# Splitting the per-step tail input into double-buffered factor loads and a resident transposed copy of x, with finer-grained reload waits on the sync queue

A Trainium2 kernel in raw Bass, reviewed for correctness before it was run.

## The reference

~~~python
import numpy as np
import jax
import jax.numpy as jnp
def _softmax(x, axis=-1):
    return jax.nn.softmax(x, axis=axis)
def _gelu(x):
    return jax.nn.gelu(x, approximate=True)
def _silu(x):
    return jax.nn.silu(x)
def _sigmoid(x):
    return jax.nn.sigmoid(x)
def _layernorm(x, axis=-1, eps=1e-05):
    m = jnp.mean(x, axis=axis, keepdims=True)
    v = jnp.var(x, axis=axis, keepdims=True)
    return (x - m) / jnp.sqrt(v + eps)
def _scatter_add(tgt, idx, src, axis=0):
    return tgt.at[idx].add(src)
def _segment_sum(src, seg, n):
    return jax.ops.segment_sum(src, seg, n)
kernel_name = 'mk_rec_standalone_d1_rec_r8_8dce69'
def setup_inputs(seed: int=0):
    np.random.seed(seed)
    _w = jnp.asarray
    def _rec_inputs():
        import jax
        import jax.numpy as jnp
        _rk = jax.random.key(seed)
        r_inputs = -0.000520686 + 1.00062 * jax.random.normal(jax.random.fold_in(_rk, 1), (512, 32, 32), jnp.float32)
        return r_inputs
    r_inputs = _rec_inputs()
    def _L0_rec_setup():
        import jax, jax.numpy as jnp
        import numpy as np
        B, N, K = (256, 32, 32)
        CIN_SIZE = [128, 128]
        key = jax.random.key(seed)
        k1, k2, k3 = jax.random.split(key, 3)
        inputs = jax.random.normal(k1, (B, N, K), dtype=jnp.float32)
        W0 = jax.random.normal(k2, (N * N, CIN_SIZE[0]), dtype=jnp.float32) * 0.04
        W1 = jax.random.normal(k3, (N * CIN_SIZE[0], CIN_SIZE[1]), dtype=jnp.float32) * 0.02
        return {'inputs': inputs, 'W0': W0, 'W1': W1}
    _L0_rec_all = _L0_rec_setup()
    _L0_rec_in = {k: v for k, v in _L0_rec_all.items() if k in ('W0', 'W1')}
    del _L0_rec_all
    return {'r_inputs': r_inputs, 'L0_rec_W0': _L0_rec_in['W0'], 'L0_rec_W1': _L0_rec_in['W1']}
def reference(r_inputs, L0_rec_W0, L0_rec_W1):
    import jax
    import jax.numpy as jnp
    def _L0_rec_ref(inputs, W0, W1):
        import jax, jax.numpy as jnp
        import numpy as np
        B, N, K = (256, 32, 32)
        CIN_SIZE = [128, 128]
        b, n, k = inputs.shape
        x = inputs
        res = []
        for W in (W0, W1):
            prev = x.shape[1]
            z = jnp.einsum('bhd,bmd->bhmd', inputs, x).reshape(b, n * prev, k)
            x = jnp.einsum('bpd,pj->bjd', z, W)
            res.append(x)
        out = jnp.sum(jnp.concatenate(res, axis=1), axis=-1)
        return out
    y = _L0_rec_ref(r_inputs, L0_rec_W0, L0_rec_W1)
    return y
_drawn_inputs = setup_inputs
def setup_inputs(seed=0):
    import zlib
    import numpy as np
    out = dict(_drawn_inputs(seed))
    spreads = {}
    factors = {}
    for name, (base, spread) in spreads.items():
        noise = np.random.default_rng([zlib.crc32(name.encode()), seed]).standard_normal(out[name].shape)
        drawn = base * np.exp(spread * noise) if base else spread * noise
        out[name] = jnp.asarray(drawn.astype(out[name].dtype))
    for name, factor in factors.items():
        out[name] = (out[name] * factor).astype(out[name].dtype)
    return out
~~~

## The kernel before

This version passed the check below.

~~~python
from contextlib import ExitStack
import concourse.bass as bass
from concourse import mybir
F32 = mybir.dt.float32
F32R = mybir.dt.float32r
ALU = mybir.AluOpType
ACT = mybir.ActivationFunctionType
P = 128
BATCH, FIELDS, DIMS = 512, 32, 32
J = 128
LANES = P // FIELDS
GROUP_B = P // DIMS
STEP_GROUPS = 4
STEP_B = GROUP_B * STEP_GROUPS
STEP_COLS = STEP_B * DIMS
STEPS = BATCH // STEP_B
CHUNK_B = P
CHUNK_STEPS = CHUNK_B // STEP_B
CHUNKS = BATCH // CHUNK_B
PAIRS = CHUNK_STEPS // 2
VIEW_START = [0, 12, 1, 0]
VIEW_STEP = [0, 1, 2, 2]
VIEWS = len(VIEW_START)
TILE_VIEWS = [(0, 1), (0, 2), (0, 3), (1, 2)]
TILES = len(TILE_VIEWS)
DIAGONAL = 2
TABLE_ROWS = FIELDS + max(a + s * (LANES - 1) for a, s in zip(VIEW_START, VIEW_STEP))
SPLIT_TILES = 3
HALVES = 2
TERMS = 4
LAST_PAIRS = FIELDS // 2
LAST_ROWS = TERMS * LAST_PAIRS
LAST_COLS = STEP_COLS // HALVES
GCOLS = (FIELDS + 1) * GROUP_B
TAIL_COLS = 2 * LAST_COLS + P
W1_LOADS = 4
def field_of(view, r, lane):
    return (r + VIEW_START[view] + lane * VIEW_STEP[view]) % FIELDS
def cin_kernel(nc, x_table, x_tail, w0_upper, w0_lower, w0_last, signs, w1, out):
    with ExitStack() as ctx:
        def sb(name, shape, dt=F32):
            return ctx.enter_context(nc.sbuf_tensor(name, shape, dt))
        def sem(name):
            return ctx.enter_context(nc.semaphore(name))
        views = [sb(f"views{p}", [P, VIEWS, STEP_COLS]) for p in range(2)]
        tail = [sb(f"tail{p}", [P, TAIL_COLS]) for p in range(2)]
        z = [sb(f"z{p}", [P, TILES, STEP_COLS]) for p in range(2)]
        z_high = [sb(f"z_high{p}", [P, SPLIT_TILES, STEP_COLS], F32R) for p in range(2)]
        z_low = [sb(f"z_low{p}", [P, SPLIT_TILES, STEP_COLS], F32R) for p in range(2)]
        z_last = [sb(f"z_last{p}", [P, LAST_COLS]) for p in range(2)]
        z_last_high = [sb(f"z_last_high{p}", [P, LAST_COLS], F32R) for p in range(2)]
        z_last_terms = [sb(f"z_last_terms{p}", [P, LAST_COLS], F32R) for p in range(2)]
        xblock = [sb(f"xblock{p}", [P, STEP_GROUPS, FIELDS + 1, GROUP_B]) for p in range(2)]
        x1_sb = sb("x1_sb", [P, STEP_COLS])
        x1_turned = sb("x1_turned", [P, STEP_GROUPS, J])
        g_sb = sb("g_sb", [P, FIELDS + 1, CHUNK_B])
        out_sb = sb("out_sb", [P, 2 * J])
        w0_sb = sb("w0_sb", [P, TILES, J])
        w0_lower_sb = sb("w0_lower_sb", [P, TILES, J])
        w0_high = sb("w0_high", [P, SPLIT_TILES, J], F32R)
        w0_low = sb("w0_low", [P, SPLIT_TILES, J], F32R)
        w0_last_sb = sb("w0_last_sb", [P, 2, J])
        w0_last_sum = sb("w0_last_sum", [P, J])
        w0_last_high = sb("w0_last_high", [P, J], F32R)
        w0_last_terms = sb("w0_last_terms", [P, HALVES, J], F32R)
        signs_sb = sb("signs_sb", [P, 2])
        w1_sb = sb("w1_sb", [P, FIELDS, J])
        ident = sb("ident", [P, P])
        x1_ps = [ctx.enter_context(nc.psum_tensor(f"x1_ps{p}", [P, STEP_COLS], F32)) for p in range(2)]
        turned_ps = ctx.enter_context(nc.psum_tensor("turned_ps", [P, STEP_GROUPS, J], F32))
        g_ps = [ctx.enter_context(nc.psum_tensor(f"g_ps{k}", [P, 512], F32)) for k in range(2)]
        out_ps = ctx.enter_context(nc.psum_tensor("out_ps", [P, 512], F32))
        views_loaded = [[sem(f"view{v}_loaded{p}") for v in range(VIEWS)] for p in range(2)]
        tail_loaded = [sem(f"tail_loaded{p}") for p in range(2)]
        w0_loaded = sem("w0_loaded")
        w1_loaded = sem("w1_loaded")
        w0_cleared = sem("w0_cleared")
        w0_folded = sem("w0_folded")
        w0_highs = sem("w0_highs")
        w0_lows = sem("w0_lows")
        constants_made = sem("constants_made")
        z_made = sem("z_made")
        z_highs = sem("z_highs")
        z_lows = sem("z_lows")
        xblock_made = sem("xblock_made")
        z_whole_used = sem("z_whole_used")
        x1_done = sem("x1_done")
        x1_copied = sem("x1_copied")
        x1_was_turned = sem("x1_was_turned")
        turned_copied = sem("turned_copied")
        g_done = sem("g_done")
        g_copied = sem("g_copied")
        out_done = sem("out_done")
        out_copied = sem("out_copied")
        out_stored = sem("out_stored")
        sp_turns = sem("sp_turns")
        pool_turns = sem("pool_turns")
        Z_OPS = 4
        PARTS = 3
        CONSTANTS = 1 + 2 + 1 + 2 * GROUP_B
        W0_FILLS = 2
        W0_LOADS = 1 + 2 + (LANES - 1) + 2
        block = ctx.enter_context(nc.Block())
        @block.sync
        def _(sp):
            def load_step(step, column, p):
                for v in range(VIEWS):
                    rows = bass.AP(x_table.tensor, x_table.offset + VIEW_START[v] * BATCH * DIMS + column,
                                   [[BATCH * DIMS, FIELDS], [VIEW_STEP[v] * BATCH * DIMS, LANES], [1, STEP_COLS]])
                    sp.dma_start(views[p][:, v, :], rows).then_inc(views_loaded[p][v], 16)
                sp.dma_start(tail[p][:, :], x_tail[step, :, :]).then_inc(tail_loaded[p], 16)
            for p in range(2):
                load_step(p, p * STEP_COLS, p)
            with sp.Fori(1, STEPS // 2) as i:
                for p in range(2):
                    step = i * 2 + p
                    column = step * STEP_COLS
                    sp.wait_ge(z_made, (step - 1) * Z_OPS).then_inc(sp_turns, 1)
                    sp.wait_ge(xblock_made, (step - 1) * GROUP_B).then_inc(sp_turns, 1)
                    load_step(step, column, p)
        @block.gpsimd
        def _(pool):
            pool.memset(w0_lower_sb[:, DIAGONAL, :], 0.0).then_inc(w0_cleared, 1)
            pool.memset(w0_last_terms[:, :, :].bitcast(F32), 0.0).then_inc(w0_cleared, 1)
            pool.memset(ident[:, :], 0.0).then_inc(constants_made, 1)
            for p in range(2):
                pool.memset(xblock[p][:, :, :, :], 0.0).then_inc(constants_made, 1)
            pool.wait_ge(constants_made, 3)
            pool.affine_select(out=ident[:, :], in_=ident[:, :], compare_op=ALU.not_equal, fill=1.0,
                               base=0, pattern=[[-1, P]], channel_multiplier=1).then_inc(constants_made, 1)
            for p in range(2):
                for b in range(GROUP_B):
                    pool.wait_ge(constants_made, 4 + p * GROUP_B + b)
                    pool.memset(xblock[p][b * DIMS:(b + 1) * DIMS, :, FIELDS, b:b + 1], 1.0)\
                        .then_inc(constants_made, 1)
            def block_diagonal(step, p, i, first):
                pool.wait_ge(tail_loaded[p], i * 16 + 16).then_inc(pool_turns, 1)
                if not first:
                    pool.wait_ge(g_done, (step - 1) * 2).then_inc(pool_turns, 1)
                else:
                    pool.wait_ge(constants_made, CONSTANTS)
                for b in range(GROUP_B):
                    rows = slice(b * DIMS, (b + 1) * DIMS)
                    if not first or p or b:
                        pool.wait_ge(xblock_made, step * GROUP_B + b).then_inc(pool_turns, 1)
                    pool.tensor_copy(xblock[p][rows, :, 0:FIELDS, b],
                                     tail[p][rows, 2 * LAST_COLS:].rearrange("p (g h) -> p g h", g=STEP_GROUPS))\
                        .then_inc(xblock_made, 1)
            for p in range(2):
                block_diagonal(p, p, 0, True)
            with pool.Fori(1, STEPS // 2) as i:
                for p in range(2):
                    block_diagonal(i * 2 + p, p, i, False)
        @block.vector
        def _(dve):
            def products(step, p, i, first):
                loaded = (i + 1) * 16
                for v in range(3):
                    dve.wait_ge(views_loaded[p][v], loaded)
                dve.tensor_tensor(z[p][:, 0:2, :], views[p][:, 0:1, :].broadcast_to([P, 2, STEP_COLS]),
                                  views[p][:, 1:3, :], ALU.mult).then_inc(z_made, 1)
                dve.wait_ge(views_loaded[p][3], loaded)
                dve.tensor_tensor(z[p][:, 2, :], views[p][:, 0, :], views[p][:, 3, :], ALU.mult).then_inc(z_made, 1)
                if not first:
                    dve.wait_ge(z_whole_used, step - 1)
                dve.tensor_tensor(z[p][:, 3, :], views[p][:, 1, :], views[p][:, 2, :], ALU.mult).then_inc(z_made, 1)
                dve.wait_ge(tail_loaded[p], loaded)
                dve.tensor_tensor(z_last[p][:, :], tail[p][:, 0:LAST_COLS], tail[p][:, LAST_COLS:2 * LAST_COLS],
                                  ALU.mult).then_inc(z_made, 1)
            def lows(step, p):
                for part, tiles in enumerate((slice(0, 2), slice(2, 3))):
                    dve.wait_ge(z_highs, step * PARTS + part + 1)
                    dve.tensor_tensor(z_low[p][:, tiles, :], z[p][:, tiles, :], z_high[p][:, tiles, :].bitcast(F32),
                                      ALU.subtract).then_inc(z_lows, 1)
                dve.wait_ge(z_highs, step * PARTS + PARTS)
                dve.scalar_tensor_tensor(out=z_last_terms[p][:, :], in0=z_last_high[p][:, :].bitcast(F32),
                                         scalar=signs_sb[:, 0:1], in1=z_last[p][:, :], op0=ALU.mult, op1=ALU.add)\
                    .then_inc(z_lows, 1)
            def fold_weights():
                dve.wait_ge(w0_loaded, 16 * W0_LOADS)
                dve.tensor_tensor(w0_sb[:, :, :], w0_sb[:, :, :], w0_lower_sb[:, :, :], ALU.add)\
                    .then_inc(w0_folded, 1)
                dve.tensor_tensor(w0_last_sum[:, :], w0_last_sb[:, 0, :], w0_last_sb[:, 1, :], ALU.add)\
                    .then_inc(w0_folded, 1)
            def weight_lows():
                dve.wait_ge(w0_highs, 2)
                dve.tensor_tensor(w0_low[:, :, :], w0_sb[:, 0:SPLIT_TILES, :], w0_high[:, :, :].bitcast(F32),
                                  ALU.subtract).then_inc(w0_lows, 1)
                dve.wait_ge(w0_cleared, W0_FILLS)
                for half in range(HALVES):
                    rows = slice(half * LAST_ROWS, (half + 1) * LAST_ROWS)
                    dve.scalar_tensor_tensor(out=w0_last_terms[rows, half, :], in0=w0_last_high[rows, :].bitcast(F32),
                                             scalar=signs_sb[rows, 1:2], in1=w0_last_sum[rows, :],
                                             op0=ALU.mult, op1=ALU.add).then_inc(w0_lows, 1)
            products(0, 0, 0, True)
            fold_weights()
            lows(0, 0)
            weight_lows()
            products(1, 1, 0, True)
            lows(1, 1)
            with dve.Fori(1, STEPS // 2) as i:
                for p in range(2):
                    products(i * 2 + p, p, i, False)
                    lows(i * 2 + p, p)
        @block.scalar
        def _(act):
            act.dma_start(w0_sb[:, :, :].rearrange("p t j -> p (t j)"), w0_upper).then_inc(w0_loaded, 16)
            for tiles in (slice(0, DIAGONAL), slice(DIAGONAL + 1, TILES)):
                act.dma_start(w0_lower_sb[:, tiles, :], w0_lower[:, tiles, :]).then_inc(w0_loaded, 16)
            act.dma_start(w0_last_sb[:, :, :], w0_last).then_inc(w0_loaded, 16)
            act.dma_start(signs_sb[:, :], signs).then_inc(w0_loaded, 16)
            act.wait_ge(w0_cleared, 1)
            for lane in range(1, LANES):
                act.dma_start(w0_lower_sb[lane:lane + (FIELDS - 1) * LANES + 1:LANES, DIAGONAL, :],
                              w0_lower[lane:lane + (FIELDS - 1) * LANES + 1:LANES, DIAGONAL, :])\
                    .then_inc(w0_loaded, 16)
            def highs(step, p, parts=range(PARTS)):
                for part in parts:
                    if part < PARTS - 1:
                        tiles = (slice(0, 2), slice(2, 3))[part]
                        act.wait_ge(z_made, step * Z_OPS + part + 1)
                        act.activation(z_high[p][:, tiles, :], z[p][:, tiles, :], ACT.Copy).then_inc(z_highs, 1)
                    else:
                        act.wait_ge(z_made, step * Z_OPS + Z_OPS)
                        act.activation(z_last_high[p][:, :], z_last[p][:, :], ACT.Copy).then_inc(z_highs, 1)
            def x1_copy(step, p):
                act.wait_ge(x1_done, step + 1)
                act.activation(x1_sb[:, :], x1_ps[p][:, :], ACT.Copy).then_inc(x1_copied, 1)
            def turned_copy(step):
                act.wait_ge(x1_was_turned, step + 1)
                act.activation(x1_turned[:, :, :], turned_ps[:, :, :], ACT.Copy).then_inc(turned_copied, 1)
            def g_copies(step, chunk_step):
                for k in range(2):
                    act.wait_ge(g_done, step * 2 + k + 1)
                    source = g_ps[k][:, 0:2 * GCOLS].rearrange("p (g h b) -> p h g b", g=2, b=GROUP_B)
                    target = g_sb[:, :, bass.ds(chunk_step * STEP_B + k * 2 * GROUP_B, 2 * GROUP_B)]
                    act.activation(target.rearrange("p h (g b) -> p h g b", g=2), source, ACT.Copy)\
                        .then_inc(g_copied, 1)
            def store(c, first=False):
                act.wait_ge(out_done, c + 1)
                if not first:
                    act.wait_ge(out_stored, c * 16)
                act.activation(out_sb[:, :], out_ps[:, 0:2 * J], ACT.Copy).then_inc(out_copied, 1)
                act.wait_ge(out_copied, c + 1)
                act.dma_start(out[bass.ds(c * CHUNK_B, CHUNK_B), :], out_sb[:, :]).then_inc(out_stored, 16)
            def turn(step, p, chunk_step, finished=None, first=False, last=False):
                if chunk_step is not None:
                    x1_copy(step - 1, 1 - p)
                if not last:
                    highs(step + 1, 1 - p, range(1))
                if chunk_step is not None:
                    turned_copy(step - 1)
                if not last:
                    highs(step + 1, 1 - p, range(1, PARTS))
                if finished is not None:
                    store(finished, first)
                if chunk_step is not None:
                    g_copies(step - 1, chunk_step)
            def chunk_start(c, first=False):
                turn(c * CHUNK_STEPS, 0, CHUNK_STEPS - 1)
                turn(c * CHUNK_STEPS + 1, 1, 0, finished=c - 1, first=first)
            def chunk_rest(c, pairs):
                with act.Fori(1, pairs) as i:
                    for p in range(2):
                        turn(c * CHUNK_STEPS + i * 2 + p, p, i * 2 + p - 1)
            highs(0, 0)
            act.wait_ge(w0_folded, 2)
            act.activation(w0_high[:, :, :], w0_sb[:, 0:SPLIT_TILES, :], ACT.Copy).then_inc(w0_highs, 1)
            act.activation(w0_last_high[:, :], w0_last_sum[:, :], ACT.Copy).then_inc(w0_highs, 1)
            for k in range(W1_LOADS):
                part = slice(k * FIELDS // W1_LOADS, (k + 1) * FIELDS // W1_LOADS)
                act.dma_start(w1_sb[:, part, :], w1[:, part, :]).then_inc(w1_loaded, 16)
            turn(0, 0, None)
            turn(1, 1, 0)
            chunk_rest(0, PAIRS)
            chunk_start(1, first=True)
            chunk_rest(1, PAIRS)
            with act.Fori(2, CHUNKS - 1) as c:
                chunk_start(c)
                chunk_rest(c, PAIRS)
            chunk_start(CHUNKS - 1)
            chunk_rest(CHUNKS - 1, PAIRS - 1)
            turn(STEPS - 2, 0, CHUNK_STEPS - 3)
            turn(STEPS - 1, 1, CHUNK_STEPS - 2, last=True)
            x1_copy(STEPS - 1, 1)
            turned_copy(STEPS - 1)
            g_copies(STEPS - 1, CHUNK_STEPS - 1)
            store(CHUNKS - 1)
            act.wait_ge(out_stored, 16 * CHUNKS)
        @block.tensor
        def _(pe):
            def split_tile(x1, p, t, start=False):
                pe.matmul(x1, w0_high[:, t, :], z_low[p][:, t, :], start=start, stop=False)
                pe.matmul(x1, w0_low[:, t, :], z_high[p][:, t, :], start=False, stop=False)
                pe.matmul(x1, w0_high[:, t, :], z_high[p][:, t, :], start=False, stop=False)
            def layer0_begin(step, p):
                pe.wait_ge(z_lows, step * PARTS + 1)
                split_tile(x1_ps[p][:, :], p, 0, start=True)
                pe.matmul(x1_ps[p][:, :], w0_sb[:, SPLIT_TILES, :], z[p][:, SPLIT_TILES, :], start=False, stop=False)\
                    .then_inc(z_whole_used, 1)
            def layer0_end(step, p):
                split_tile(x1_ps[p][:, :], p, 1)
                pe.wait_ge(z_lows, step * PARTS + PARTS)
                for t in range(2, SPLIT_TILES):
                    split_tile(x1_ps[p][:, :], p, t)
                for half in range(HALVES):
                    last = pe.matmul(x1_ps[p][:, half * LAST_COLS:(half + 1) * LAST_COLS], w0_last_terms[:, half, :],
                                     z_last_terms[p][:, :], start=False, stop=(half == HALVES - 1))
                last.then_inc(x1_done, 1)
            def turn_x1(step):
                pe.wait_ge(x1_copied, step + 1)
                for g in range(STEP_GROUPS):
                    last = pe.transpose(turned_ps[:, g, :], x1_sb[:, g * P:(g + 1) * P], ident[:, :])
                last.then_inc(x1_was_turned, 1)
            def layer1_gram(step, p, first):
                pe.wait_ge(xblock_made, (step + 1) * GROUP_B)
                pe.wait_ge(turned_copied, step + 1)
                for g in range(STEP_GROUPS):
                    if g % 2 == 0 and not first:
                        pe.wait_ge(g_copied, step * 2 - 1 + g // 2)
                    last = pe.matmul(g_ps[g // 2][:, (g % 2) * GCOLS:(g % 2 + 1) * GCOLS], x1_turned[:, g, :],
                                     xblock[p][:, g, :, :].rearrange("p h b -> p (h b)"), start=True, stop=True)
                    if g % 2 == 1:
                        last.then_inc(g_done, 1)
            def output(c, first=False):
                pe.wait_ge(g_copied, (c + 1) * (2 * CHUNK_STEPS))
                if first:
                    pe.wait_ge(w1_loaded, 16 * W1_LOADS)
                else:
                    pe.wait_ge(out_copied, c)
                pe.matmul(out_ps[:, 0:J], g_sb[:, FIELDS, :], ident[:, :], start=True, stop=True)
                for h in range(FIELDS):
                    last = pe.matmul(out_ps[:, J:2 * J], g_sb[:, h, :], w1_sb[:, h, :],
                                     start=(h == 0), stop=(h == FIELDS - 1))
                last.then_inc(out_done, 1)
            def turn(step, p, finished=None, first=False):
                layer0_begin(step, p)
                turn_x1(step - 1)
                layer0_end(step, p)
                if finished is not None:
                    output(finished, first)
                layer1_gram(step - 1, 1 - p, first and finished is None)
            def chunk_start(c, first=False):
                turn(c * CHUNK_STEPS, 0)
                turn(c * CHUNK_STEPS + 1, 1, finished=c - 1, first=first)
            def chunk_rest(c):
                with pe.Fori(1, PAIRS) as i:
                    for p in range(2):
                        turn(c * CHUNK_STEPS + i * 2 + p, p)
            pe.wait_ge(w0_lows, 1 + HALVES)
            pe.wait_ge(constants_made, CONSTANTS)
            layer0_begin(0, 0)
            layer0_end(0, 0)
            turn(1, 1, first=True)
            chunk_rest(0)
            chunk_start(1, first=True)
            chunk_rest(1)
            with pe.Fori(2, CHUNKS) as c:
                chunk_start(c)
                chunk_rest(c)
            turn_x1(STEPS - 1)
            layer1_gram(STEPS - 1, 1, False)
            output(CHUNKS - 1)
def kernel(r_inputs, L0_rec_W0, L0_rec_W1):
    import numpy as np
    import concourse.bacc as bacc
    from concourse.bass_utils import run_bass_kernel_spmd
    x = np.ascontiguousarray(r_inputs)
    x_rows = x.transpose(1, 0, 2).reshape(FIELDS, BATCH * DIMS)
    table = x_rows[[f % FIELDS for f in range(TABLE_ROWS)]]
    grouped = x.reshape(STEPS, HALVES, STEP_GROUPS // HALVES, GROUP_B, FIELDS, DIMS)
    by_field = grouped.transpose(0, 1, 4, 2, 3, 5).reshape(STEPS, HALVES, 1, FIELDS, LAST_COLS)
    shape = (STEPS, HALVES, TERMS, LAST_PAIRS, LAST_COLS)
    factor = np.broadcast_to(by_field[:, :, :, :LAST_PAIRS], shape)
    partner = np.broadcast_to(by_field[:, :, :, LAST_PAIRS:], shape)
    x_by_dim = x.reshape(STEPS, STEP_GROUPS, GROUP_B, FIELDS, DIMS).transpose(0, 2, 4, 1, 3)
    tail = np.concatenate([factor.reshape(STEPS, P, LAST_COLS), partner.reshape(STEPS, P, LAST_COLS),
                           x_by_dim.reshape(STEPS, P, P)], axis=2)
    w0 = np.asarray(L0_rec_W0)
    rows = [(r, lane) for r in range(FIELDS) for lane in range(LANES)]
    upper = [[field_of(a, r, l) * FIELDS + field_of(b, r, l) for a, b in TILE_VIEWS] for r, l in rows]
    lower = [[field_of(b, r, l) * FIELDS + field_of(a, r, l) for a, b in TILE_VIEWS] for r, l in rows]
    last = [[i * FIELDS + i + LAST_PAIRS, (i + LAST_PAIRS) * FIELDS + i]
            for _ in range(HALVES * TERMS) for i in range(LAST_PAIRS)]
    signs = [[-float(term // 2), -float(term % 2)]
             for _ in range(HALVES) for term in range(TERMS) for _ in range(LAST_PAIRS)]
    arrays = {
        "x_table": table,
        "x_tail": tail,
        "w0_upper": w0[upper].reshape(P, TILES * J),
        "w0_lower": w0[lower],
        "w0_last": w0[last],
        "signs": np.array(signs, np.float32),
        "w1": np.asarray(L0_rec_W1).reshape(FIELDS, P, J).transpose(1, 0, 2),
    }
    arrays = {name: np.ascontiguousarray(a) for name, a in arrays.items()}
    nc = bacc.Bacc("TRN2", target_bir_lowering=False, num_devices=1)
    args = [nc.dram_tensor(name, a.shape, F32, kind="ExternalInput").ap() for name, a in arrays.items()]
    out = nc.dram_tensor("out", (BATCH, 2 * J), F32, kind="ExternalOutput").ap()
    cin_kernel(nc, *args, out)
    result = run_bass_kernel_spmd(nc, [arrays], core_ids=[0])
    return result.results[0]["out"]
~~~

## The change

The old per-step tail carried both the factor pairs for the last product and the transposed x for the block-diagonal operand, so its buffer could be refilled only after both VectorE and GpSimd had used it. This version keeps the whole transposed x resident in SBUF, loaded in two DMAs, and GpSimd slices it by step. The factor pairs get their own small double buffer. The sync queue then reloads each view as soon as the last product that reads it is done, which prefetches inputs earlier and removes its wait on GpSimd.

~~~diff
--- before.py
+++ after.py
@@ -31,27 +31,27 @@
 LAST_PAIRS = FIELDS // 2
 LAST_ROWS = TERMS * LAST_PAIRS
 LAST_COLS = STEP_COLS // HALVES
 GCOLS = (FIELDS + 1) * GROUP_B
-TAIL_COLS = 2 * LAST_COLS + P
 W1_LOADS = 4
 def field_of(view, r, lane):
     return (r + VIEW_START[view] + lane * VIEW_STEP[view]) % FIELDS
-def cin_kernel(nc, x_table, x_tail, w0_upper, w0_lower, w0_last, signs, w1, out):
+def cin_kernel(nc, x_table, x_last, x_dims, w0_upper, w0_lower, w0_last, signs, w1, out):
     with ExitStack() as ctx:
         def sb(name, shape, dt=F32):
             return ctx.enter_context(nc.sbuf_tensor(name, shape, dt))
         def sem(name):
             return ctx.enter_context(nc.semaphore(name))
         views = [sb(f"views{p}", [P, VIEWS, STEP_COLS]) for p in range(2)]
-        tail = [sb(f"tail{p}", [P, TAIL_COLS]) for p in range(2)]
+        factors = [sb(f"factors{p}", [P, 2, LAST_COLS]) for p in range(2)]
         z = [sb(f"z{p}", [P, TILES, STEP_COLS]) for p in range(2)]
         z_high = [sb(f"z_high{p}", [P, SPLIT_TILES, STEP_COLS], F32R) for p in range(2)]
         z_low = [sb(f"z_low{p}", [P, SPLIT_TILES, STEP_COLS], F32R) for p in range(2)]
         z_last = [sb(f"z_last{p}", [P, LAST_COLS]) for p in range(2)]
         z_last_high = [sb(f"z_last_high{p}", [P, LAST_COLS], F32R) for p in range(2)]
         z_last_terms = [sb(f"z_last_terms{p}", [P, LAST_COLS], F32R) for p in range(2)]
         xblock = [sb(f"xblock{p}", [P, STEP_GROUPS, FIELDS + 1, GROUP_B]) for p in range(2)]
+        x_by_dim = sb("x_by_dim", [P, STEPS, STEP_GROUPS, FIELDS])
         x1_sb = sb("x1_sb", [P, STEP_COLS])
         x1_turned = sb("x1_turned", [P, STEP_GROUPS, J])
         g_sb = sb("g_sb", [P, FIELDS + 1, CHUNK_B])
         out_sb = sb("out_sb", [P, 2 * J])
@@ -70,9 +70,11 @@
         turned_ps = ctx.enter_context(nc.psum_tensor("turned_ps", [P, STEP_GROUPS, J], F32))
         g_ps = [ctx.enter_context(nc.psum_tensor(f"g_ps{k}", [P, 512], F32)) for k in range(2)]
         out_ps = ctx.enter_context(nc.psum_tensor("out_ps", [P, 512], F32))
         views_loaded = [[sem(f"view{v}_loaded{p}") for v in range(VIEWS)] for p in range(2)]
-        tail_loaded = [sem(f"tail_loaded{p}") for p in range(2)]
+        factors_loaded = [sem(f"factors_loaded{p}") for p in range(2)]
+        x_by_dim_begun = sem("x_by_dim_begun")
+        x_by_dim_loaded = sem("x_by_dim_loaded")
         w0_loaded = sem("w0_loaded")
         w1_loaded = sem("w1_loaded")
         w0_cleared = sem("w0_cleared")
         w0_folded = sem("w0_folded")
@@ -102,23 +104,39 @@
         W0_LOADS = 1 + 2 + (LANES - 1) + 2
         block = ctx.enter_context(nc.Block())
         @block.sync
         def _(sp):
-            def load_step(step, column, p):
-                for v in range(VIEWS):
-                    rows = bass.AP(x_table.tensor, x_table.offset + VIEW_START[v] * BATCH * DIMS + column,
-                                   [[BATCH * DIMS, FIELDS], [VIEW_STEP[v] * BATCH * DIMS, LANES], [1, STEP_COLS]])
-                    sp.dma_start(views[p][:, v, :], rows).then_inc(views_loaded[p][v], 16)
-                sp.dma_start(tail[p][:, :], x_tail[step, :, :]).then_inc(tail_loaded[p], 16)
-            for p in range(2):
-                load_step(p, p * STEP_COLS, p)
-            with sp.Fori(1, STEPS // 2) as i:
+            def load_view(v, column, p):
+                rows = bass.AP(x_table.tensor, x_table.offset + VIEW_START[v] * BATCH * DIMS + column,
+                               [[BATCH * DIMS, FIELDS], [VIEW_STEP[v] * BATCH * DIMS, LANES], [1, STEP_COLS]])
+                sp.dma_start(views[p][:, v, :], rows).then_inc(views_loaded[p][v], 16)
+            def load_factors(step, p):
+                sp.dma_start(factors[p][:, :, :].rearrange("p k c -> p (k c)"), x_last[step, :, :])\
+                    .then_inc(factors_loaded[p], 16)
+            def load_pair(i):
                 for p in range(2):
                     step = i * 2 + p
-                    column = step * STEP_COLS
-                    sp.wait_ge(z_made, (step - 1) * Z_OPS).then_inc(sp_turns, 1)
-                    sp.wait_ge(xblock_made, (step - 1) * GROUP_B).then_inc(sp_turns, 1)
-                    load_step(step, column, p)
+                    used = (step - 2) * Z_OPS
+                    sp.wait_ge(z_made, used + 2).then_inc(sp_turns, 1)
+                    for v in (0, 3):
+                        load_view(v, step * STEP_COLS, p)
+                    sp.wait_ge(z_made, used + 3).then_inc(sp_turns, 1)
+                    for v in (1, 2):
+                        load_view(v, step * STEP_COLS, p)
+                    sp.wait_ge(z_made, used + 4).then_inc(sp_turns, 1)
+                    load_factors(step, p)
+            for p in range(2):
+                for v in range(VIEWS):
+                    load_view(v, p * STEP_COLS, p)
+                load_factors(p, p)
+                if p == 0:
+                    sp.dma_start(x_by_dim[:, 0:CHUNK_STEPS, :, :].rearrange("p s g h -> p (s g h)"),
+                                 x_dims[:, 0:CHUNK_STEPS * P]).then_inc(x_by_dim_begun, 16)
+            load_pair(1)
+            sp.dma_start(x_by_dim[:, CHUNK_STEPS:, :, :].rearrange("p s g h -> p (s g h)"),
+                         x_dims[:, CHUNK_STEPS * P:]).then_inc(x_by_dim_loaded, 16)
+            with sp.Fori(2, STEPS // 2) as i:
+                load_pair(i)
         @block.gpsimd
         def _(pool):
             pool.memset(w0_lower_sb[:, DIAGONAL, :], 0.0).then_inc(w0_cleared, 1)
             pool.memset(w0_last_terms[:, :, :].bitcast(F32), 0.0).then_inc(w0_cleared, 1)
@@ -132,26 +150,28 @@
                 for b in range(GROUP_B):
                     pool.wait_ge(constants_made, 4 + p * GROUP_B + b)
                     pool.memset(xblock[p][b * DIMS:(b + 1) * DIMS, :, FIELDS, b:b + 1], 1.0)\
                         .then_inc(constants_made, 1)
-            def block_diagonal(step, p, i, first):
-                pool.wait_ge(tail_loaded[p], i * 16 + 16).then_inc(pool_turns, 1)
+            def block_diagonal(step, p, first=False):
                 if not first:
                     pool.wait_ge(g_done, (step - 1) * 2).then_inc(pool_turns, 1)
-                else:
-                    pool.wait_ge(constants_made, CONSTANTS)
                 for b in range(GROUP_B):
                     rows = slice(b * DIMS, (b + 1) * DIMS)
-                    if not first or p or b:
+                    if not (first and p == 0 and b == 0):
                         pool.wait_ge(xblock_made, step * GROUP_B + b).then_inc(pool_turns, 1)
-                    pool.tensor_copy(xblock[p][rows, :, 0:FIELDS, b],
-                                     tail[p][rows, 2 * LAST_COLS:].rearrange("p (g h) -> p g h", g=STEP_GROUPS))\
-                        .then_inc(xblock_made, 1)
+                    pool.tensor_copy(xblock[p][rows, :, 0:FIELDS, b], x_by_dim[rows, bass.ds(step, 1), :, :]
+                                     .rearrange("p s g h -> p (s g) h")).then_inc(xblock_made, 1)
+            pool.wait_ge(constants_made, CONSTANTS)
+            pool.wait_ge(x_by_dim_begun, 16)
             for p in range(2):
-                block_diagonal(p, p, 0, True)
-            with pool.Fori(1, STEPS // 2) as i:
+                block_diagonal(p, p, first=True)
+            with pool.Fori(1, PAIRS) as i:
                 for p in range(2):
-                    block_diagonal(i * 2 + p, p, i, False)
+                    block_diagonal(i * 2 + p, p)
+            pool.wait_ge(x_by_dim_loaded, 16)
+            with pool.Fori(PAIRS, STEPS // 2) as i:
+                for p in range(2):
+                    block_diagonal(i * 2 + p, p)
         @block.vector
         def _(dve):
             def products(step, p, i, first):
                 loaded = (i + 1) * 16
@@ -163,11 +183,10 @@
                 dve.tensor_tensor(z[p][:, 2, :], views[p][:, 0, :], views[p][:, 3, :], ALU.mult).then_inc(z_made, 1)
                 if not first:
                     dve.wait_ge(z_whole_used, step - 1)
                 dve.tensor_tensor(z[p][:, 3, :], views[p][:, 1, :], views[p][:, 2, :], ALU.mult).then_inc(z_made, 1)
-                dve.wait_ge(tail_loaded[p], loaded)
-                dve.tensor_tensor(z_last[p][:, :], tail[p][:, 0:LAST_COLS], tail[p][:, LAST_COLS:2 * LAST_COLS],
-                                  ALU.mult).then_inc(z_made, 1)
+                dve.wait_ge(factors_loaded[p], loaded)
+                dve.tensor_tensor(z_last[p][:, :], factors[p][:, 0, :], factors[p][:, 1, :], ALU.mult).then_inc(z_made, 1)
             def lows(step, p):
                 for part, tiles in enumerate((slice(0, 2), slice(2, 3))):
                     dve.wait_ge(z_highs, step * PARTS + part + 1)
                     dve.tensor_tensor(z_low[p][:, tiles, :], z[p][:, tiles, :], z_high[p][:, tiles, :].bitcast(F32),
@@ -372,11 +391,9 @@
     by_field = grouped.transpose(0, 1, 4, 2, 3, 5).reshape(STEPS, HALVES, 1, FIELDS, LAST_COLS)
     shape = (STEPS, HALVES, TERMS, LAST_PAIRS, LAST_COLS)
     factor = np.broadcast_to(by_field[:, :, :, :LAST_PAIRS], shape)
     partner = np.broadcast_to(by_field[:, :, :, LAST_PAIRS:], shape)
-    x_by_dim = x.reshape(STEPS, STEP_GROUPS, GROUP_B, FIELDS, DIMS).transpose(0, 2, 4, 1, 3)
-    tail = np.concatenate([factor.reshape(STEPS, P, LAST_COLS), partner.reshape(STEPS, P, LAST_COLS),
-                           x_by_dim.reshape(STEPS, P, P)], axis=2)
+    x_by_dim = x.reshape(STEPS, STEP_GROUPS, GROUP_B, FIELDS, DIMS).transpose(2, 4, 0, 1, 3)
     w0 = np.asarray(L0_rec_W0)
     rows = [(r, lane) for r in range(FIELDS) for lane in range(LANES)]
     upper = [[field_of(a, r, l) * FIELDS + field_of(b, r, l) for a, b in TILE_VIEWS] for r, l in rows]
     lower = [[field_of(b, r, l) * FIELDS + field_of(a, r, l) for a, b in TILE_VIEWS] for r, l in rows]
@@ -385,9 +402,10 @@
     signs = [[-float(term // 2), -float(term % 2)]
              for _ in range(HALVES) for term in range(TERMS) for _ in range(LAST_PAIRS)]
     arrays = {
         "x_table": table,
-        "x_tail": tail,
+        "x_last": np.concatenate([factor.reshape(STEPS, P, LAST_COLS), partner.reshape(STEPS, P, LAST_COLS)], axis=2),
+        "x_dims": x_by_dim.reshape(P, STEPS * P),
         "w0_upper": w0[upper].reshape(P, TILES * J),
         "w0_lower": w0[lower],
         "w0_last": w0[last],
         "signs": np.array(signs, np.float32),
~~~

## The check

The check is the build for the chip, then a run in the instruction-level simulator with its race detector on. The run must end, and the outputs must be finite and agree with the reference within bounds. The ways it can end:

A. it passes
B. a data race: two accesses to the same memory (SBUF, PSUM or DRAM) that nothing orders, a PSUM bank conflict among them
C. a semaphore race: a wait that different increments can meet, or an increment or clear that is not ordered with a wait and can change what the wait sees
D. deadlock or hang: instructions wait on each other for ever, whether the build finds the cycle, the simulator stops, or the run times out
E. NaN or inf turns up in an output or on the way
F. wrong values: finite, but they differ from the reference by more than the check allows
G. a read of memory that was never written or still holds another tile's data, or an access out of bounds
H. the build refuses the kernel: no space, an operand or instruction that the hardware rules do not allow, or a check of the builder such as low-precision accumulation
I. the chip stops the program with an error

## The review, before the run

**View reloads (WAR).** SP overwrites `views[p]`, and only VectorE reads them. Step s uses `used = (step - 2) * Z_OPS`, the count before step s-2 of the same parity.
- Product 1 of s-2 (count used+1) reads views 0, 1, 2. Product 2 (used+2) reads 0 and 3. Product 3 (used+3) reads 1 and 2. Product 4 (used+4) reads the factors.
- SP reloads `for v in (0, 3)` after used+2, `(1, 2)` after used+3, and factors after used+4. Each wait covers the last reader.
- Example: step 2 waits for 2, 3, 4; step 3 waits for 6, 7, 8; step 31 waits for 118, 119, 120 of 128.
- Only VectorE increments `z_made`, in order. ScalarE already waited on intermediate values of it in the passing version.

**Load semaphores.** `views_loaded[p][v]` and `factors_loaded[p]` never have two DMAs in flight. VectorE must pass the wait for step s-2 before the product that permits the next load. Values `(i + 1) * 16` match one DMA per parity per pair.

**Resident x.** The first DMA writes `x_by_dim[:, 0:CHUNK_STEPS]`, steps 0–7, and raises `x_by_dim_begun`. The second writes steps 8–31 and raises `x_by_dim_loaded`.
- GpSimd waits on the first semaphore before steps 0 and 1. `pool.Fori(1, PAIRS)` covers steps 2–7.
- It waits on the second before `pool.Fori(PAIRS, STEPS // 2)`, steps 8–31. No step is missed or repeated.
- The second DMA may run while the first loop reads, but those bytes are disjoint: each read is 128 floats at `step * 128`, below 1024. Nothing rewrites the tensor.

**xblock.** The write after step s-2's read is ordered by `pool.wait_ge(g_done, (step - 1) * 2)`, the final count of `layer1_gram(step - 2)`. The constants wait now stands once before both first calls. The chain of `xblock_made` waits skips only step 0, b 0, as before. PE still waits for `(step + 1) * GROUP_B`.

**Lost ordering.** The old SP wait on `xblock_made` also ordered VectorE after GpSimd, and through it after old grams. Nothing needs that path.
- Tile 3 is guarded by `z_whole_used`.
- `z_high`, `z_low` and `z_last_terms` are guarded because ScalarE does `x1_copy(step - 1, 1 - p)` (waiting on `x1_done`) before `highs(step + 1, ...)`, and VectorE waits on those highs.
- `g_sb`, `g_ps`, `turned_ps`, `x1_sb` and `out_ps` keep their own semaphores.

**Deadlock.** Both initial steps load unconditionally. `load_pair(1)` needs only products 0 and 1, which need weights and ScalarE but not GpSimd beyond its opening fills. The second resident DMA is issued once `z_made` reaches 8, long before GpSimd needs step 8. No SP wait is on `xblock_made` any more.

**Layout.** `transpose(2, 4, 0, 1, 3)` gives rows (b, d) and columns (step, g, h), the old per-step block with step moved inside the row. `x_last` is 2×256 columns and matches `factors` viewed as `p (k c)`. The `arrays` order matches the new signature, and no use of `tail` or `TAIL_COLS` remains in the kernel.

**Space.** `x_by_dim` takes 16 KiB per partition. The whole kernel needs about 134 KiB, against roughly 208 KiB usable by the Trainium skill's SBUF page. PSUM is unchanged. Two more semaphores bring the count to about 35.

**Numerics.** The products, splits and matmuls are untouched.

**Least trusted place.** `x_by_dim[rows, bass.ds(step, 1), :, :].rearrange("p s g h -> p (s g) h")` is the first register-held address on a GpSimd operand here. The merge is legal: s has size 1 and stride 128 = 4×32, giving [32, 4, 32] on both sides. ScalarE already uses `bass.ds` with integers and loop values, followed by a rearrange. Step never exceeds 31. A race detector that treated a dynamic read as the whole tensor would complain here, but the simulator resolves addresses.

Chances: A 0.91, B 0.025, C 0.01, D 0.01, E 0.005, F 0.01, G 0.01, H 0.015, I 0.005.

Forecast: A

## The result

The version passed the check.

## Why

The pass fits an ordering that can be read from the code at each risky place.

**View reloads.** SP writes `views[p]` and only VectorE reads it. For step s the base `used = (step - 2) * Z_OPS` counts every product before step s-2.
- Views 0 and 3 are last read by the second product, so `sp.wait_ge(z_made, used + 2)` covers them.
- Views 1 and 2 are last read by the third product, which writes `z[p][:, 3, :]`, so `used + 3` covers them.
- The factors are read by the fourth, so `used + 4` covers them.

For step 2 the values are 2, 3, 4; for step 31 they are 118, 119, 120, below the total of 128. Waiting only for `used + 1` before view 0, or moving views 1 and 2 up to `used + 2`, would let a DMA overwrite a view that a product may still be reading. That would be a data race (not run).

**The resident x.** The first DMA fills steps 0 to 7, and `pool.wait_ge(x_by_dim_begun, 16)` stands before their first use. The second fills steps 8 to 31, and `pool.wait_ge(x_by_dim_loaded, 16)` stands before `pool.Fori(PAIRS, STEPS // 2)`, whose first step is 8. The second DMA may run while the first GpSimd loop reads, but the bytes are disjoint: a read at step s starts at element `s * 128`, and steps 2 to 7 end before element 1024.

The two DMAs have separate semaphores. SP issues the second after `z_made` reaches 8. If both had been in flight on one shared semaphore, increments of the second could have met a wait of 16. The Trainium skill's page "DMA: Bandwidth & Descriptors" describes this mixing for two DMAs in flight on one semaphore (not run here).

**Place of the second DMA.** It stands after `load_pair(1)` and before SP's loop. Moved behind the loop, it would deadlock (not run):
- GpSimd would wait before step 8, so PE would stop at the gram of step 8, inside its turn 9.
- ScalarE would stop at `g_copies` for step 8, also in its turn 9, and never make the highs of step 11.
- VectorE would stop in `lows` of step 11 with `z_made` at 48.
- SP would wait for 50 at step 14 and never leave the loop.

**The dropped SP wait.** The old `sp.wait_ge(xblock_made, (step - 1) * GROUP_B)` protected the tail buffer, which GpSimd read. GpSimd no longer reads any buffer that SP refills. `xblock` keeps `pool.wait_ge(g_done, (step - 1) * 2)`, which covers all grams up to step s-2. `z` tile 3 keeps `z_whole_used`; `z_high`, `z_low` and `z_last_terms` keep the path through `x1_done`, `x1_copy` and `z_highs`.

**Layout.** `transpose(2, 4, 0, 1, 3)` puts (b, d) on partitions and (step, g, h) along the row, which is what `x_by_dim[rows, bass.ds(step, 1), :, :]` slices. Keeping the old `transpose(0, 2, 4, 1, 3)` with the new reshape would have kept the size and scrambled the values (not run).

**Not settled.** Nothing was reported here for the register-held reads of the first GpSimd loop beside the second DMA into the same tensor, where a detector that treated a dynamic read as the whole tensor would complain; how it treats other register-held reads the result does not show. No timing is shown, so the earlier prefetch is unmeasured.

## On a chip

The pass says nothing of speed. The Trainium skill's page "SBUF — State Buffer" says that a VectorE instruction with two SBUF inputs contends with a GpSimd instruction that reads SBUF, so the products and the `xblock` copies may still block each other on a chip. No chip run is shown.

## The review in hindsight

The forecast was right. The deciding step was to list each product's views by hand and set them beside the three waits: "Product 2 (used+2) reads 0 and 3. Product 3 (used+3) reads 1 and 2." The second was to ask what else the removed `xblock_made` wait had ordered, and to find another path for each buffer.

Two points were thinner than they read. The sentence "the simulator resolves addresses" was stated without a line to support it; what the code supports is that the reads and the second DMA touch disjoint bytes. The deadlock paragraph checked that the second DMA is issued early, but did not say that its place before SP's loop is what makes this safe.

## What to carry to other kernels

When a reload wait is made finer, list for each buffer the last instruction on each engine that reads it and check that the awaited counts include those instructions, at the first and last trip. When a wait is removed, look for every other buffer it ordered by chance and name the path that still orders each. When a one-time load is split in two, check that each part has its own semaphore if a reader waits for one part alone while both may be in flight, that each reader waits for the part it reads, and that the later part is issued before any loop that needs its readers to make progress.
